# A change to a kernel

A Trainium2 kernel in raw Bass. Each change is traced through the code before it is run; then its result is given, and at the end why.

## The inputs

From the reference program:

~~~python
kernel_name = 'mk_xattn_ffn_d4_seqx_r8_63d3e1'
~~~

The reference program's inputs, by name, type and shape:

~~~text
x: float32 [16, 56, 256]
ctx_512: float32 [16, 1500, 64]
L0_xattn_Wq: float32 [2048, 256]
L0_xattn_w_kc_q: float32 [16, 128, 192]
L0_xattn_w_kc_kv: float32 [16, 128, 64]
L0_xattn_W_qr: float32 [16, 192, 64]
L0_xattn_W_kr: float32 [16, 64, 64]
L0_xattn_Wo: float32 [256, 2048]
L0_ffn_gate_w: float32 [32, 256]
L0_ffn_Wg: float32 [32, 256, 96]
L0_ffn_Wu: float32 [32, 256, 96]
L0_ffn_Wd: float32 [32, 96, 256]
L0_ffn_cWg: float32 [16, 256, 128]
L0_ffn_cWu: float32 [16, 256, 128]
L0_ffn_cWd: float32 [16, 128, 256]
L1_xattn_Wq: float32 [2048, 256]
L1_xattn_w_kc_q: float32 [16, 128, 192]
L1_xattn_w_kc_kv: float32 [16, 128, 64]
L1_xattn_W_qr: float32 [16, 192, 64]
L1_xattn_W_kr: float32 [16, 64, 64]
L1_xattn_Wo: float32 [256, 2048]
L1_ffn_gate_w: float32 [256, 32]
L1_ffn_w_gate: float32 [32, 256, 96]
L1_ffn_w_up: float32 [32, 256, 96]
L1_ffn_w_down: float32 [32, 96, 256]
L2_xattn_Wq: float32 [256, 256]
L2_xattn_Wkv_expand: float32 [512, 64]
L2_xattn_Wout: float32 [256, 256]
L2_ffn_gate_w: float32 [1024, 256]
L2_ffn_up_w: float32 [1024, 256]
L2_ffn_down_w: float32 [256, 1024]
L3_xattn_Wq: float32 [2048, 256]
L3_xattn_w_kc_q: float32 [16, 128, 192]
L3_xattn_w_kc_kv: float32 [16, 128, 64]
L3_xattn_W_qr: float32 [16, 192, 64]
L3_xattn_W_kr: float32 [16, 64, 64]
L3_xattn_Wo: float32 [256, 2048]
L3_ffn_w_gate: float32 [1024, 256]
L3_ffn_w_up: float32 [1024, 256]
L3_ffn_w_down: float32 [256, 1024]
~~~

## The kernel

This version passes the check below. Parts that the changes do not touch are left out, as marked.

~~~python
from contextlib import ExitStack
import concourse.bass as bass
from concourse import mybir
F32 = mybir.dt.float32
F32R = mybir.dt.float32r
BF16 = mybir.dt.bfloat16
U32 = mybir.dt.uint32
ALU = mybir.AluOpType
ACT = mybir.ActivationFunctionType
AX = mybir.AxisListType
B, S, D = 16, 56, 256
T = B * S
NT = T // 128
H = 16
DC = 64
L = 1500
KC = 12
KP = L // KC
HN = T // 2
NB = HN // S
# ... lines 21 to 26 stand in the diff
        self.sem, self.base = sem, 0
    def at(self, n):
        return n + self.base
class Core:
    def __init__(self, nc, ctx):
        self.nc, self.ctx, self.counts = nc, ctx, {}
    def count(self, name):
        if name not in self.counts:
            self.counts[name] = Count(self.ctx.enter_context(self.nc.semaphore(name)))
        return self.counts[name]
def arrays_of(nc, ctx, tag):
    def sb(name, shape, dt=F32):
        return ctx.enter_context(nc.sbuf_tensor(f"{tag}_{name}", shape, dt))
    def ps(name, shape, dt=F32):
        return ctx.enter_context(nc.psum_tensor(f"{tag}_{name}", shape, dt))
    return sb, ps
def start(K, ins):
    nc = K.nc
    loaded = K.count("start_loaded")
    with nc.Block() as block:
        @block.sync
        def _(sp):
            sp.dma_start(K.x[:, :, :], ins["x"].rearrange("(t p) d -> p t d", p=128)).then_inc(loaded.sem, 16)
            sp.dma_start(K.ident[:, :], ins["ident"]).then_inc(loaded.sem, 16)
            sp.dma_start(K.identb[:, :], ins["identb"]).then_inc(loaded.sem, 16)
def finish(K, out):
    nc = K.nc
    stored = K.count("finish_stored")
# ... lines 55 to 59 left out
def rope_keys(K, ins):
    nc = K.nc
    tables, loaded = K.count("rk_tables"), [K.count(f"rk_loaded{u}") for u in range(2)]
    coss, sins, roped, turned, vkept, thigh = (K.count(f"rk_{n}") for n in ("coss", "sins", "roped", "turned", "vkept", "thigh"))
    tlow = K.count("rk_tlow")
    stored_v, stored_t = [K.count(f"rk_stored_v{u}") for u in range(2)], [K.count(f"rk_stored_t{u}") for u in range(2)]
    started = K.count("start_loaded")
    STEPS = B // 2
    HD = DC // 2
    with ExitStack() as ctx:
        sb, ps = arrays_of(nc, ctx, "rk")
        kn = sb("kn", [KP, 2, 2, KC * DC])
        kc, ks = sb("kc", [KP, 2, KC, 2, DC]), sb("ks", [KP, 2, KC, 2, DC])
        cos, sin = sb("cos", [KP, KC * DC]), sb("sin", [KP, KC * DC])
        vn = sb("vn", [KP, 2, 2, KC * DC])
        th, tl = sb("th", [128, 2, L], F32R), sb("tl", [128, 2, L], F32R)
        pt = ps("pt", [128, 2, 3, 512])
        nat = ins["kn"].rearrange("(i t) p n -> p i t n", t=2)
        vdram = K.v_dram.rearrange("(i t) p n -> p i t n", t=2)
# ... lines 79 to 82 left out
            return a.rearrange("p c t d -> p t c d")
        with nc.Block() as block:
            @block.sync
            def _(sp):
# ... lines 87 to 99 stand in the diff
                with eng.Fori(1, STEPS // 2) as j:
                    for u in range(2):
                        step(j * 2 + u, u, j, False)
            @block.gpsimd
# ... lines 104 to 110 stand in the diff
                        for t in range(2):
                            last = nc.gpsimd.tensor_tensor(ks[:, u, :, t, to:to + HD], chunks(kn[:, u])[:, t, :, of:of + HD],
                                                           sin[:, :].rearrange("p (c d) -> p c d", d=DC)[:, :, to:to + HD], ALU.mult)
                        last.then_inc(sins.sem, 1)
                loops(pool, step)
            @block.vector
# ... lines 117 to 123 stand in the diff
                    nc.vector.tensor_tensor(by_batch(kc[:, u]), chunks(kn[:, u]),
                                            cos[:, None, :].to_broadcast([KP, 2, KC * DC]).rearrange("p t (c d) -> p t c d", d=DC), ALU.mult).then_inc(coss.sem, 1)
                    dve.wait_ge(coss.sem, coss.at(i + 1))
                    dve.wait_ge(sins.sem, sins.at((i + 1) * 2))
# ... lines 128 to 134 stand in the diff
                        dve.wait_ge(stored_t[u].sem, stored_t[u].at(j * 32))
                    nc.vector.tensor_tensor(tl[:, u, :].rearrange("p (g n) -> p g n", g=3), pt[:, u, :, 0:4 * KP],
                                            th[:, u, :].bitcast(F32).rearrange("p (g n) -> p g n", g=3), ALU.subtract).then_inc(tlow.sem, 1)
                loops(dve, step)
            @block.tensor
            def _(pe):
                pe.wait_ge(started.sem, started.at(48))
                def step(i, u, j, fresh):
# ... lines 143 to 145 left out
                    for c in range(KC):
                        at = (c % 4) * KP
                        last = nc.tensor.transpose(pt[:, u, c // 4, at:at + KP], kc[:, u, c, :, :].rearrange("p t d -> p (t d)"), K.ident[0:KP, 0:KP])
# ... lines 149 to 151 left out
            def _(act):
                def step(i, u, j, fresh):
                    act.wait_ge(turned.sem, turned.at(i + 1))
                    if not fresh:
# ... lines 156 to 169 stand in the diff
        self.K = K
        self.stat, self.aggr, self.std, self.rstd, self.normed, self.vareps = (K.count(f"ln_{n}") for n in (
            "stat", "aggr", "std", "rstd", "normed", "vareps"))
        sb, _ = arrays_of(K.nc, ctx, f"norm{self.stat.base}")
        self.st, self.mv = sb("st", [128, NT, 6]), sb("mv", [128, NT, 2])
        self.sd, self.rs = sb("sd", [128, NT]), sb("rs", [128, NT])
    def vector(self, dve):
        nc, K = self.K.nc, self.K
# ... lines 178 to 186 left out
        nc.vector.reciprocal(self.rs[:, :], self.sd[:, :]).then_inc(rstd.sem, 1)
        dve.wait_ge(rstd.sem, rstd.at(1))
        for t in range(NT):
            nc.vector.tensor_scalar(K.xn[:, t, :], K.x[:, t, :], self.mv[:, t, 0:1], self.rs[:, t:t + 1],
                                    ALU.subtract, ALU.mult).then_inc(normed.sem, 1)
# ... lines 192 to 197 left out
def layernorm(K, plain, split, norm=True):
    nc = K.nc
    turned, copied, lowed = (K.count(f"ln_{n}") for n in ("turned", "copied", "lowed"))
    copies = plain + split
    with ExitStack() as ctx:
        sb, ps = arrays_of(nc, ctx, f"ln{turned.base}_{K.count('ln_stat').base}")
        tp = ps("tp", [128, NT, 512])
        own = Norm(K, ctx) if norm else None
        with nc.Block() as block:
# ... lines 207 to 225 left out
            def _(pe):
                for t in range(NT if copies else 0):
                    if own is not None:
                        pe.wait_ge(own.normed.sem, own.normed.at(t + 1))
# ... lines 230 to 242 left out
        last = nc.vector.tensor_tensor(K.Al[:, 2 * g + a].rearrange("p c z d -> p z c d"), have[:, a],
                                       K.Ah[:, 2 * g + a].bitcast(F32).rearrange("p c z d -> p z c d"), ALU.subtract)
    return last
FOLD_LOADS = (("wqr", "wkr"), ("kckv", "wo"), ("kcq",), ("wq",))
def fold_weights(K, layer, side):
# ... lines 248 to 250 left out
    return {name: side.enter_context(nc.sbuf_tensor(f"fold{layer}_{name}", shape, F32, side="right")) for name, shape in shapes}
def load_fold_weights(K, ins, layer, weights, sp, k):
    loaded = K.count(f"fold_loaded{layer}")
    for name in FOLD_LOADS[k]:
        dims = " ".join("abcd"[:len(weights[name].shape) - 1])
        sp.dma_start(weights[name][:].rearrange(f"p {dims} -> p ({dims})"), ins[f"{name}{layer}"]).then_inc(loaded.sem, 16)
def fold_mla(K, layer, weights, rope):
    nc = K.nc
    loaded, made, kept = K.count(f"fold_loaded{layer}"), K.count("fold_made"), K.count("fold_kept")
    high = K.count("fold_high")
    with ExitStack() as ctx:
        sb, ps = arrays_of(nc, ctx, f"fold{layer}")
        wqr, wkr, kckv, wo, kcq, wq = (weights[name] for name in ("wqr", "wkr", "kckv", "wo", "kcq", "wq"))
        F = K.F if rope else sb("F", [CQ, H, 2, DC])
        G = sb("G", [128, H, DC])
        bank = ps("bank", [128, 8, 512])
        norm = Norm(K, ctx)
        n_groups = 8 + (H if rope else 8)
        with nc.Block() as block:
            @block.tensor
            def _(pe):
                pe.wait_ge(loaded.sem, loaded.at(96))
# ... lines 273 to 347 left out
def fold_mha(K, ins):
    nc = K.nc
    HD = D // H
    loaded, made, kept = K.count("fold_loaded2"), K.count("fold_made"), K.count("fold_kept")
    high = K.count("fold_high")
    with ExitStack() as ctx:
        sb, ps = arrays_of(nc, ctx, "fold2")
        norm = Norm(K, ctx)
        wq, wk, wv, wout = sb("wq", [HD, H, D]), sb("wk", [HD, H, DC]), sb("wv", [HD, H, DC]), sb("wout", [HD, H, D])
        bank = ps("bank", [128, 8, 512])
# ... lines 358 to 398 left out
def queries(K, qT, ahead=None):
    nc = K.nc
    made, kept = K.count("q_made"), [K.count("q_kept0"), K.count("q_kept1")]
    with ExitStack() as ctx:
        sb, ps = arrays_of(nc, ctx, f"q{made.base}")
        bank = ps("bank", [128, 4, 2, 512])
        with nc.Block() as block:
# ... lines 406 to 410 left out
            def _(dve):
                for a in range(1, H // 2, 2):
                    dve.wait_ge(made.sem, made.at(a + 1))
                    nc.vector.tensor_copy(qT[:, a, :].rearrange("p (n s) -> p n s", n=2), bank[:, a % 4, :, 0:HN]).then_inc(kept[1].sem, 1)
            @block.scalar
            def _(act):
                for a in range(0, H // 2, 2):
                    act.wait_ge(made.sem, made.at(a + 1))
                    nc.scalar.copy(qT[:, a, :].rearrange("p (n s) -> p n s", n=2), bank[:, a % 4, :, 0:HN]).then_inc(kept[0].sem, 1)
# ... lines 420 to 432 left out
def rope_queries(K, ins, qT):
    nc = K.nc
    tabled, big, bigs, roped = (K.count(f"rq_{n}") for n in ("tabled", "big", "bigs", "roped"))
    made, kept = K.count("q_made"), K.count("rq_kept")
    with ExitStack() as ctx:
        sb, ps = arrays_of(nc, ctx, "rq")
# ... lines 439 to 441 left out
        bank = ps("bank", [128, 2, 2, 512])
        out = ps("out", [128, 2, 2, 512])
        with nc.Block() as block:
# ... lines 445 to 471 left out
            def _(dve):
                dve.wait_ge(tabled.sem, tabled.at(16))
                for h in range(H):
                    if h >= 2:
                        dve.wait_ge(roped.sem, roped.at(2 * (h - 1)))
                    for k, (z, t) in enumerate(((0, 0), (0, 3), (1, 1), (1, 2))):
                        dve.wait_ge(big.sem, big.at(2 * h + z + 1))
                        nc.vector.tensor_tensor(prod[:, h % 2, t, :].rearrange("p (n s) -> p n s", n=2), bank[0:CQ, z, :, 0:HN],
                                                tab[:, t, :].rearrange("p (n s) -> p n s", n=2), ALU.mult).then_inc(bigs.sem, 1)
# ... lines 481 to 489 left out
            def _(act):
                for a in range(H // 2):
                    act.wait_ge(made.sem, made.at(2 * a + 2))
                    nc.scalar.copy(qT[:, a, :].rearrange("p (n s) -> p n s", n=2), out[:, a % 2, :, 0:HN]).then_inc(kept.sem, 1)
# ... lines 494 to 498 left out
class Keys:
    def __init__(self, K, layer, side):
        self.K = K
        def sb(name, shape, dt=F32R):
            return side.enter_context(K.nc.sbuf_tensor(f"keys{layer}_{name}", shape, dt, side="right"))
        self.kr, self.kh, self.kl = (sb(n, [128, 2, L]) for n in ("kr", "kh", "kl"))
        self.v = sb("v", [KP, 2, KC, DC], F32)
        self.krld, self.kld, self.vld = ([K.count(f"at_{n}{u}") for u in range(2)] for n in ("krld", "kld", "vld"))
    def half(self, sp, part, rows, b, u, landed):
        for z in range(2):
            sp.dma_start(part[64 * z:64 * z + 64, u, :].bitcast(F32), rows[bass.ds(b, 1), :, :].rearrange("i p n -> p (i n)")).then_inc(landed.sem, 16)
    def load_rounded(self, sp, b, u):
        self.half(sp, self.kr, self.K.th_dram, b, u, self.krld[u])
    def load_keys(self, sp, b, u):
        self.half(sp, self.kh, self.K.th_dram, b, u, self.kld[u])
        self.half(sp, self.kl, self.K.tl_dram, b, u, self.kld[u])
    def load_values(self, sp, b, u):
        sp.dma_start(self.v[:, u, :, :].rearrange("p c d -> p (c d)"),
                     self.K.v_dram[bass.ds(b, 1), :, :].rearrange("i p n -> p (i n)")).then_inc(self.vld[u].sem, 16)
    def load_first(self, sp):
        self.load_rounded(sp, 0, 0)
        self.load_keys(sp, 0, 0)
        self.load_values(sp, 0, 0)
        self.load_rounded(sp, 1, 1)
        self.load_keys(sp, 1, 1)
# ... lines 524 to 554 stand in the diff
            with eng.Fori(1, B // 2 - 1) as j:
                for u in range(2):
                    step(j * 2 + u, u, j)
            for u in range(2):
                step(B - 2 + u, u, B // 2 - 1)
        def early(b, n):
            return isinstance(b, int) and b < n
        def late(b, n):
            return isinstance(b, int) and b >= n
        def of_batch(a, b):
            return a[:, :, bass.ds(b * S, S)]
        def by_head(a):
            return a.rearrange("p (a s) -> p a s", s=S)
        with nc.Block() as block:
            @block.sync
            def _(sp):
                def step(b, u, j):
                    if not early(b, 1) and not late(b, B - 1):
                        sp.wait_ge(scored.sem, scored.at(b * KC))
                        keys.load_keys(sp, b + 1, 1 - u)
                    if not late(b, B - 2):
                        sp.wait_ge(maxed.sem, maxed.at((b + 1) * MP))
                        keys.load_rounded(sp, b + 2, u)
                    if not early(b, 1) and not late(b, B - 1):
                        sp.wait_ge(valued.sem, valued.at(b * KC))
                        keys.load_values(sp, b + 1, 1 - u)
                if not loaded_first:
                    keys.load_first(sp)
# ... lines 583 to 591 stand in the diff
                low(0, 0)
                def step(b, u, j):
                    for i in range(PAIRS):
                        slot = 2 * ((u + i // 2) % 2) + i % 2
                        pool.wait_ge(exped.sem, exped.at(b * KC + 2 * i + 2))
                        if i % 2 == 0 and not (early(b, 1) and i // 2 < 2):
# ... lines 598 to 604 stand in the diff
                            nc.gpsimd.tensor_tensor(pp[:, slot - 1, :, :], pp[:, slot - 1, :, :], pp[:, slot, :, :], ALU.add).then_inc(quaded.sem, 1)
                loops(pool, step)
            @block.tensor
            def _(pe):
# ... lines 609 to 635 stand in the diff
                    part = slice(c * KP, (c + 1) * KP)
                    for z, half in enumerate(halves):
                        nc.tensor.matmul(sc[0:KP, c % 2, z, 0:W], pick[half, :], shift[half, u, :], start=True, stop=False)
                    for z, half in enumerate(halves):
                        nc.tensor.matmul(sc[0:KP, c % 2, z, 0:W], kh[half, u, part], qh[half, u, :], start=False, stop=False)
                    for z, half in enumerate(halves):
                        nc.tensor.matmul(sc[0:KP, c % 2, z, 0:W], kh[half, u, part], ql[half, u, :], start=False, stop=False)
                    for z, half in enumerate(halves):
                        last = nc.tensor.matmul(sc[0:KP, c % 2, z, 0:W], kl[half, u, part], qh[half, u, :], start=False, stop=True)
                    last.then_inc(scored.sem, 1)
                def value(b, u, j, c):
                    if c == 0:
                        pe.wait_ge(vld[u].sem, vld[u].at((j + 1) * 16))
                        if not early(b, 1):
                            pe.wait_ge(kept.sem, kept.at(b))
                    pe.wait_ge(exped.sem, exped.at(b * KC + c + 1))
                    for z in range(2):
                        last = nc.tensor.matmul(cx[64 * z:64 * z + 64, 0, 0:W], v[:, u, c, :], p[:, c % SLOTS, z, :], start=c == 0, stop=c == KC - 1)
                    last.then_inc(valued.sem, 1)
                def total(b, u, i):
                    pe.wait_ge(quaded.sem, quaded.at(b * QUADS + i + 1))
                    for z in range(2):
# ... lines 658 to 709 stand in the diff
                        if not (early(b, 1) and c < SLOTS):
                            act.wait_ge(valued.sem, valued.at(b * KC + c - SLOTS + 1))
# ... lines 712 to 725 stand in the diff
                    nc.vector.tensor_reduce(mx3[:, u, at:at + 1], pm[0:PW, m % 2, 0:MW], AX.X, ALU.max).then_inc(maxread.sem, 1)
                def combine(b, u):
# ... lines 728 to 775 stand in the diff
        kld[u].base += B // 2 * 64
        vld[u].base += B // 2 * 16
def project(K, ahead=None):
    nc = K.nc
    made, added = K.count("pr_made"), K.count("pr_added")
    with ExitStack() as ctx:
        sb, ps = arrays_of(nc, ctx, f"pr{made.base}")
        bank = ps("bank", [128, 4, 512])
# ... lines 784 to 804 left out
def attend_causal(K, ins, qT):
    nc = K.nc
    consts, padded, qcopied, vcopied, scored, masked, topped, shifted, exped, summed, recip, normed, turned, kept, valued, stored = (
        K.count(f"ca_{n}") for n in ("consts", "padded", "qcopied", "vcopied", "scored", "masked", "topped", "shifted", "exped", "summed",
                                     "recip", "normed", "turned", "kept", "valued", "stored"))
    latld = K.count("ca_latld")
    NA, PW, W = H // 4, 2 * S, H // 2 * S
    HALVES = (0, 64)
    with ExitStack() as ctx:
        sb, ps = arrays_of(nc, ctx, "ca")
# ... lines 815 to 820 left out
        sc = ps("sc", [128, 2, 2, 512])
# ... lines 822 to 825 left out
        def by_head(a):
            return a.rearrange("p (a s) -> p a s", s=S)
        with nc.Block() as block:
            @block.sync
            def _(sp):
# ... lines 831 to 834 left out
                for at in HALVES:
                    sp.dma_start(lat[at:at + S, :, at:at + DC], ins["lat"].rearrange("b s d -> s b d")).then_inc(latld.sem, 16)
            @block.gpsimd
            def _(pool):
# ... lines 839 to 843 left out
                def queries_of(b, u):
                    if not is_first(b, 2):
                        pool.wait_ge(scored.sem, scored.at(b - 1))
                    nc.gpsimd.tensor_copy(by_head(q[:, u, :]), qT[:, :, bass.ds(b * S, S)]).then_inc(qcopied.sem, 1)
                    nc.gpsimd.tensor_copy(k[:, u, None, :], latT[:, bass.ds(b, 1), :]).then_inc(qcopied.sem, 1)
                def values_of(b, u):
                    if not is_first(b, 2):
                        pool.wait_ge(valued.sem, valued.at(b - 1))
                    nc.gpsimd.tensor_copy(v[:, u, None, :], lat[:, bass.ds(b, 1), :]).then_inc(vcopied.sem, 1)
# ... lines 853 to 866 left out
            def _(pe):
                pe.wait_ge(padded.sem, padded.at(2))
                def score(b, u):
                    pe.wait_ge(qcopied.sem, qcopied.at(2 * b + 2))
                    if not is_first(b, 2):
                        pe.wait_ge(masked.sem, masked.at(b - 1))
                    for a in range(NA):
                        for z, at in enumerate(HALVES):
                            last = nc.tensor.matmul(sc[0:PW, u, z, a * S:(a + 1) * S], q[at:at + DC, u, a * PW:(a + 1) * PW], k[at:at + DC, u, :],
                                                    start=True, stop=True)
                    last.then_inc(scored.sem, 1)
# ... lines 878 to 884 left out
                def value(b, u):
                    pe.wait_ge(kept.sem, kept.at(b + 1))
                    pe.wait_ge(vcopied.sem, vcopied.at(b + 1))
                    if not is_first(b, 2):
                        pe.wait_ge(stored.sem, stored.at(b - 1))
                    nc.tensor.matmul(cx[:, u, 0:W], v[:, u, :], pT[:, u, :], start=True, stop=True).then_inc(valued.sem, 1)
# ... lines 891 to 911 left out
            def _(dve):
                dve.wait_ge(consts.sem, consts.at(48))
                def front(b, u):
# ... lines 915 to 918 left out
                    rows = sm[:, u, :, :, :].rearrange("p z a s -> p (z a) s")
# ... lines 920 to 968 left out
def route(K, ins, layer, top_k, cw, cws, capacity, ahead=None):
    nc = K.nc
    loaded, scored, shifted, exped = (K.count(f"ro_{n}") for n in ("loaded", "scored", "shifted", "exped"))
    chain, counted = K.count("ro_chain"), K.count("ro_counted")
    W = NT * E
    links = [0]
    with ExitStack() as ctx:
        sb, ps = arrays_of(nc, ctx, f"ro{layer}")
        gw = sb("gw", [128, 2, E])
        names = "sh ex sig score gt eq pre keep sel wsel"
        sh, ex, sig, score, gt, eq, pre, keep, sel, wsel = (sb(n, [128, NT, E]) for n in names.split())
# ... lines 980 to 982 left out
        before = sb("before", [128, 2, 128])
# ... lines 984 to 992 left out
                sp.dma_start(before[:, :, :], ins["before"]).then_inc(loaded.sem, 16)
# ... lines 994 to 1076 left out
        sb, ps = arrays_of(nc, ctx, f"cr{turned.base}")
# ... lines 1078 to 1096 left out
def experts(K, tag, n_experts, width, w_gate, w_up, w_down, cw_rows, ahead=None, beside=None):
# ... lines 1098 to 1104 left out
    G = n_experts // NGR
# ... lines 1106 to 1111 left out
    spread = cw_rows.rearrange("(n e) t -> n e t", e=G)
    parts = [(k, e, max(e * width - k * 128, 0), min((e + 1) * width - k * 128, 128)) for k in range(TG) for e in range(G)
             if e * width < (k + 1) * 128 and (e + 1) * width > k * 128]
    with ExitStack() as ctx:
        sb, ps = arrays_of(nc, ctx, f"ex{tag}")
# ... lines 1117 to 1125 left out
        def halves(a):
# ... lines 1127 to 1137 left out
        def early(m, n):
            return isinstance(m, int) and m < n
# ... lines 1140 to 1296 left out
class Fp8Weights:
    W, PARTS, STEPS = 2048, 24, 9
    def __init__(self, K, side):
        nc = self.nc = K.nc
        self.loaded, self.chain = K.count("fw_loaded"), K.count("fw_chain")
        def sb(name, shape):
            return side.enter_context(nc.sbuf_tensor(f"fw_{name}", shape, F32, side="right"))
        self.part = 3 * self.W // self.PARTS
# ... lines 1305 to 1310 left out
    def quantise(self, dve, m):
# ... lines 1312 to 1317 left out
        part = self.q[:, :, :].rearrange("p k n -> p (k n)")[:, bass.ds(m * self.part, self.part)]
# ... lines 1319 to 1322 left out
    turned, kept = K.count("fw_turned"), [K.count(f"fw_kept{u}") for u in range(2)]
    with ExitStack() as ctx:
        sb, ps = arrays_of(nc, ctx, "fw")
        bank = ps("bank", [128, 8, 512])
# ... lines 1327 to 1357 left out
    I = 1024
# ... lines 1359 to 1362 left out
        sb, ps = arrays_of(nc, ctx, "ff")
# ... lines 1364 to 1469 left out
def load_ternary_weights(K, ins, sp):
    loaded = K.count("tw_loaded")
# ... lines 1472 to 1474 left out
def ffn_ternary_weights(K, ins, gT, uT, dT, ws):
    nc = K.nc
    loaded, chain, rowed, total, ready, turned, kept = (K.count(f"tw_{n}") for n in (
        "loaded", "chain", "rowed", "total", "ready", "turned", "kept"))
    links = [0]
    W = 2048
    with ExitStack() as ctx:
        sb, ps = arrays_of(nc, ctx, "tw")
        w, q = K.ternary_weights, sb("q", [128, 3, W], BF16)
        sums, rws = sb("sums", [128, 3]), sb("rws", [128, 3])
        ones = sb("ones", [128, 128])
        tot = ps("tot", [128, 512])
        bank = ps("bank", [128, 4, 1024], BF16)
# ... lines 1488 to 1531 left out
def ffn_ternary(K, gT, uT, dT, ws):
    nc = K.nc
    I = 1024
# ... lines 1535 to 1538 left out
    with ExitStack() as ctx:
        sb, ps = arrays_of(nc, ctx, "ft")
        xm, xs, xr = sb("xm", [128, NT]), sb("xs", [128, NT]), sb("xr", [128, NT])
        gs, us = sb("gs", [128, NT]), sb("us", [128, NT])
        hm, hs, hr, ds = sb("hm", [128, NT]), sb("hs", [128, NT]), sb("hr", [128, NT]), sb("ds", [128, NT])
# ... lines 1544 to 1648 left out
def mega_kernel(nc, ins, out, stages=None):
    with ExitStack() as ctx:
        K = Core(nc, ctx)
        K.x = ctx.enter_context(nc.sbuf_tensor("x_stream", [128, NT, D], F32))
        K.xn = ctx.enter_context(nc.sbuf_tensor("x_normed", [128, NT, D], F32))
        K.xnT = ctx.enter_context(nc.sbuf_tensor("x_normed_turned", [128, 2, T], F32))
        K.ident = ctx.enter_context(nc.sbuf_tensor("identity", [128, 128], F32))
        K.identb = ctx.enter_context(nc.sbuf_tensor("identity_bf16", [128, 128], BF16))
        K.th_dram = nc.dram_tensor("keys_turned_high", [B, DC, L], F32, kind="Internal").ap()
        K.tl_dram = nc.dram_tensor("keys_turned_low", [B, DC, L], F32, kind="Internal").ap()
        K.v_dram = nc.dram_tensor("keys_roped", [B, KP, KC * DC], F32, kind="Internal").ap()
        K.cw_rows = [nc.dram_tensor(f"choice_{n}", [e, T], F32, kind="Internal").ap() for n, e in enumerate((E, E // 2, E))]
        start(K, ins)
        todo = 8 if stages is None else stages
        K.fold = ExitStack()
        K.fold_weights = fold_weights(K, 0, K.fold)
        rope_keys(K, ins)
        def attention(layer):
            with ExitStack() as own:
                def sb(name, shape):
                    return own.enter_context(nc.sbuf_tensor(f"{name}_{layer}", shape, F32))
                K.Bt = sb("Bt", [128, H // 2, D])
                with ExitStack() as early:
                    qT = early.enter_context(nc.sbuf_tensor(f"qT_{layer}", [128, H // 2, T], F32))
                    with ExitStack() as folded:
                        def fsb(name, shape, dt=F32R):
                            return folded.enter_context(nc.sbuf_tensor(f"{name}_{layer}", shape, dt))
# ... lines 1676 to 1708 left out
        def feed_forward(layer):
# ... lines 1710 to 1715 left out
            with ExitStack() as own:
                def sb(name, shape, dt=F32):
                    return own.enter_context(nc.sbuf_tensor(f"{name}_f{layer}", shape, dt))
# ... lines 1719 to 1748 left out
def kernel(_stages=None, **inputs):
# ... lines 1750 to 1804 left out
    ins = {n: nc.dram_tensor(f"in_{n}", t.shape, _mybir.dt.from_np(t.dtype), kind="ExternalInput").ap() for n, t in put.items()}
# ... lines 1806 to 1809 left out
~~~

## The check

Each version is built for the chip and then run in the instruction-level simulator with its race detector on. The run must end, and the outputs must be finite and agree with the reference within bounds. A version can fail by a data race, a semaphore race, a deadlock, NaN or inf, wrong values, a read of memory that it has not written, or a refusal by the build. The simulator fills memory that was never written with NaN and refuses most reads of bytes that still belong to an earlier tile. The race detector takes semaphore waits and drains, with what follows from them, as order. Queue order serves between TensorE's matmuls and transposes, except in the row-tile case below; on another engine it does not order a compute instruction's write after an earlier compute instruction's read, whatever the distance. It also counts as data races, when nothing orders them, two engines on one PSUM bank and 32-partition quadrant, reads included; two matmuls from different row tiles of one tiling mode into one bank and quadrant; and two Pool instructions in which different Q7 cores both read or both write the same 16 partitions, the cores being counted from each operand's start partition. A wait on an engine's compute instruction covers its earlier compute instructions. Most reads of SBUF or PSUM bytes last written under another tensor's name are refused, padding included.

## Change 1, to the kernel above

~~~diff
--- before.py
+++ after.py
@@ -21,6 +21,7 @@
 CQ = 96
 E = 32
 EPS = 1e-5
+SPLIT = (slice(0, 112), slice(112, KP))
 assert HN <= 512 and KP * KC == L and NT * 128 == T
 class Count:
     def __init__(self, sem):
@@ -87,13 +88,15 @@
                 for n, a in (("cos_n", cos), ("sin_n", sin)):
                     sp.dma_start(a[:, :], ins[n]).then_inc(tables.sem, 16)
                 for u in range(2):
-                    sp.dma_start(kn[:, u, None, :, :], nat[:, u:u + 1, :, :]).then_inc(loaded[u].sem, 16)
+                    for rows in SPLIT:
+                        sp.dma_start(kn[rows, u, None, :, :], nat[rows, u:u + 1, :, :]).then_inc(loaded[u].sem, 16)
                 for k in range(4):
                     load_fold_weights(K, ins, 0, K.fold_weights, sp, k)
                 with sp.Fori(1, STEPS // 2) as j:
                     for u in range(2):
                         sp.wait_ge(roped.sem, roped.at(j * 2 + u - 1))
-                        sp.dma_start(kn[:, u, None, :, :], nat[:, bass.ds(j * 2 + u, 1), :, :]).then_inc(loaded[u].sem, 16)
+                        for rows in SPLIT:
+                            sp.dma_start(kn[rows, u, None, :, :], nat[rows, bass.ds(j * 2 + u, 1), :, :]).then_inc(loaded[u].sem, 16)
             def loops(eng, step):
                 for u in range(2):
                     step(u, u, 0, True)
@@ -104,7 +107,7 @@
             def _(pool):
                 pool.wait_ge(tables.sem, tables.at(32))
                 def step(i, u, j, fresh):
-                    pool.wait_ge(loaded[u].sem, loaded[u].at((j + 1) * 16))
+                    pool.wait_ge(loaded[u].sem, loaded[u].at((j + 1) * 32))
                     if not fresh:
                         pool.wait_ge(roped.sem, roped.at(i - 1))
                     for to, of in ((0, HD), (HD, 0)):
@@ -117,7 +120,7 @@
             def _(dve):
                 dve.wait_ge(tables.sem, tables.at(32))
                 def step(i, u, j, fresh):
-                    dve.wait_ge(loaded[u].sem, loaded[u].at((j + 1) * 16))
+                    dve.wait_ge(loaded[u].sem, loaded[u].at((j + 1) * 32))
                     if not fresh:
                         dve.wait_ge(turned.sem, turned.at(i - 1))
                         dve.wait_ge(vkept.sem, vkept.at(i - 1))
@@ -128,7 +131,7 @@
                     nc.vector.tensor_tensor(kc[:, u], kc[:, u], ks[:, u], ALU.add).then_inc(roped.sem, 1)
                     dve.wait_ge(roped.sem, roped.at(i + 1))
                     if not fresh:
-                        dve.wait_ge(stored_v[u].sem, stored_v[u].at(j * 16))
+                        dve.wait_ge(stored_v[u].sem, stored_v[u].at(j * 32))
                     nc.vector.tensor_copy(chunks(vn[:, u]), by_batch(kc[:, u])).then_inc(vkept.sem, 1)
                     dve.wait_ge(thigh.sem, thigh.at(i + 1))
                     if not fresh:
@@ -156,14 +159,15 @@
                         act.wait_ge(stored_t[u].sem, stored_t[u].at(j * 32))
                     nc.scalar.copy(th[:, u, :].rearrange("p (g n) -> p g n", g=3), pt[:, u, :, 0:4 * KP]).then_inc(thigh.sem, 1)
                     act.wait_ge(vkept.sem, vkept.at(i + 1))
-                    act.dma_start(vdram[:, bass.ds(i, 1), :, :], vn[:, u, None, :, :]).then_inc(stored_v[u].sem, 16)
+                    for rows in SPLIT:
+                        act.dma_start(vdram[rows, bass.ds(i, 1), :, :], vn[rows, u, None, :, :]).then_inc(stored_v[u].sem, 16)
                     act.wait_ge(thigh.sem, thigh.at(i + 1))
                     act.dma_start(hdram[:, bass.ds(i, 1), :], th[:, u, None, :].bitcast(F32)).then_inc(stored_t[u].sem, 16)
                     act.wait_ge(tlow.sem, tlow.at(i + 1))
                     act.dma_start(ldram[:, bass.ds(i, 1), :], tl[:, u, None, :].bitcast(F32)).then_inc(stored_t[u].sem, 16)
                 loops(act, step)
                 for u in range(2):
-                    act.wait_ge(stored_v[u].sem, stored_v[u].at(STEPS // 2 * 16))
+                    act.wait_ge(stored_v[u].sem, stored_v[u].at(STEPS // 2 * 32))
                     act.wait_ge(stored_t[u].sem, stored_t[u].at(STEPS // 2 * 32))
 class Norm:
     def __init__(self, K, ctx):
@@ -524,31 +528,35 @@
         self.load_values(sp, 1, 1)
 def attend(K, layer, qT, keys, loaded_first):
     nc = K.nc
-    names = ("const", "qhigh", "qlow", "scored", "exped", "valued", "paired", "quaded", "dened", "kept", "freed", "maxed", "maxread",
+    names = ("const", "qround", "qhigh", "qlow", "scored", "exped", "valued", "paired", "quaded", "dened", "kept", "freed", "maxed", "maxread",
              "maxcomb", "rowed", "shifts", "recip")
-    (const, qhigh, qlow, scored, exped, valued, paired, quaded, dened, kept, freed, maxed, maxread, maxcomb, rowed, shifts, recip) = (
+    (const, qround, qhigh, qlow, scored, exped, valued, paired, quaded, dened, kept, freed, maxed, maxread, maxcomb, rowed, shifts, recip) = (
         K.count(f"at_{n}") for n in names)
+    cleared = K.count("at_cleared")
     kr, kh, kl, v, krld, kld, vld = keys.kr, keys.kh, keys.kl, keys.v, keys.krld, keys.kld, keys.vld
     W = H // 2 * S
     NP, PW = 4, 2 * S
     NM, MW = 3, L // 3
     MP = 2 * NP * NM
     PAIRS, SLOTS, QUADS = KC // 2, 6, KC // 4
+    LAG = 2
     AHEAD = 4
-    PARTS = 4
+    PARTS = (slice(0, 3 * S), slice(3 * S, 6 * S), slice(6 * S, W))
     assert W <= 512 and NP * PW == W and AHEAD + 4 * (PAIRS - 1) == MP
     with ExitStack() as ctx:
         sb, ps = arrays_of(nc, ctx, f"at{layer}")
-        qh, ql = sb("qh", [128, 2, W], F32R), sb("ql", [128, 2, W], F32R)
+        qr, qh, ql = sb("qr", [128, 2, W], F32R), sb("qh", [128, 2, W], F32R), sb("ql", [128, 2, W], F32R)
         p = sb("p", [KP, SLOTS, 2, W])
         pp = sb("pp", [KP, 4, 2, W])
         mx3, mx = sb("mx3", [PW, 2, MP]), sb("mx", [PW, 2, 2 * NP])
         shift, pick = sb("shift", [128, 2, W], F32R), sb("pick", [128, KP], F32R)
+        own = sb("own", [64 + NP, NP])
         ones = sb("ones", [KP, DC])
         cs, rden = sb("cs", [128, 2, 2, W]), sb("rden", [128, W])
         sc = ps("sc", [128, 2, 2, 512])
         cx = ps("cx", [128, 2, 512])
         pm = ps("pm", [128, 2, 512])
+        row = sc[0:64 + NP, 1, :, W:W + S]
         def loops(eng, step):
             for u in range(2):
                 step(u, u, 0)
@@ -583,9 +591,14 @@
                 loops(sp, step)
             @block.gpsimd
             def _(pool):
-                for n, (part, value) in enumerate(((shift[:, :, :], 0.0), (pick[:, :], 0.0), (pick[0:1, :], 1.0), (pick[64:65, :], 1.0), (ones[:, :].bitcast(F32R), 1.0))):
+                for n, (part, value) in enumerate(((shift[:, :, :], 0.0), (pick[:, :], 0.0), (pick[0:NP, :], 1.0), (pick[64:64 + NP, :], 1.0),
+                                                   (ones[:, :].bitcast(F32R), 1.0), (own[:, :].bitcast(F32R), 0.0))):
                     nc.gpsimd.memset(part.bitcast(F32), value).then_inc(const.sem, 1)
                     pool.wait_ge(const.sem, const.at(n + 1))
+                for z in range(2):
+                    rows = slice(64 * z, 64 * z + NP)
+                    nc.gpsimd.tensor_copy(own[rows, :], K.ident[rows, 64 * z:64 * z + NP]).then_inc(const.sem, 1)
+                    pool.wait_ge(const.sem, const.at(7 + z))
                 def low(b, u):
                     nc.gpsimd.tensor_tensor(by_head(ql[:, u, :]), of_batch(qT, b), by_head(qh[:, u, :].bitcast(F32)), ALU.subtract).then_inc(qlow.sem, 1)
                 pool.wait_ge(qhigh.sem, qhigh.at(1))
@@ -598,7 +611,7 @@
                             pool.wait_ge(dened.sem, dened.at(b * QUADS + i // 2 - 1))
                         nc.gpsimd.tensor_tensor(pp[:, slot, :, :], p[:, 2 * i % SLOTS, :, :], p[:, (2 * i + 1) % SLOTS, :, :],
                                                 ALU.add).then_inc(paired.sem, 1)
-                        if i == 0 and not late(b, B - 1):
+                        if i == 1 and not late(b, B - 1):
                             low(b + 1, 1 - u)
                         if i % 2:
                             pool.wait_ge(paired.sem, paired.at(b * PAIRS + i + 1))
@@ -609,27 +622,25 @@
                 def piece(b, u, j, m):
                     if m == 0:
                         pe.wait_ge(krld[u].sem, krld[u].at((j + 1) * 32))
-                        pe.wait_ge(qhigh.sem, qhigh.at(b + 1))
-                        if not early(b, 1):
-                            pe.wait_ge(shifts.sem, shifts.at(b * 2))
-                    if m >= 2:
+                        pe.wait_ge(qround.sem, qround.at(b + 1))
+                    if not (early(b, 1) and m < 2):
                         pe.wait_ge(maxread.sem, maxread.at(b * MP + m - 1))
                     z, a, n = m % 2, m // 2 // NM, m // 2 % NM
                     half = slice(64 * z, 64 * z + 64)
-                    nc.tensor.matmul(pm[0:PW, m % 2, 0:MW], qh[half, u, a * PW:(a + 1) * PW], kr[half, u, n * MW:(n + 1) * MW],
+                    nc.tensor.matmul(pm[0:PW, m % 2, 0:MW], qr[half, u, a * PW:(a + 1) * PW], kr[half, u, n * MW:(n + 1) * MW],
                                      start=True, stop=True).then_inc(maxed.sem, 1)
                 def rows(b, u):
                     pe.wait_ge(maxcomb.sem, maxcomb.at(b + 1))
                     for z in range(2):
-                        for a in range(NP):
-                            last = nc.tensor.matmul(pm[64 * z:64 * z + 1, z, a * PW:(a + 1) * PW], mx[:, u, z * NP + a:z * NP + a + 1],
-                                                    K.ident[0:PW, 0:PW], start=True, stop=True)
+                        for n in range(2):
+                            last = nc.tensor.matmul(sc[64 * z:64 * z + NP, 1, n, W:W + S], mx[:, u, z * NP:(z + 1) * NP],
+                                                    K.ident[0:PW, n * S:(n + 1) * S], start=True, stop=True)
                     last.then_inc(rowed.sem, 1)
                 def score(b, u, j, c):
                     if c == 0:
                         pe.wait_ge(kld[u].sem, kld[u].at((j + 1) * 64))
                         pe.wait_ge(qlow.sem, qlow.at(b + 1))
-                        pe.wait_ge(shifts.sem, shifts.at((b + 1) * 2))
+                        pe.wait_ge(shifts.sem, shifts.at(b + 1))
                     if not (early(b, 1) and c < 2):
                         pe.wait_ge(exped.sem, exped.at(b * KC + c - 1))
                     halves = (slice(0, 64), slice(64, 128))
@@ -658,52 +669,57 @@
                         last = nc.tensor.matmul(cx[64 * z:64 * z + 64, 1, 0:W], ones[:, :], pp[:, 2 * ((u + i) % 2), z, :],
                                                 start=i == 0, stop=i == QUADS - 1)
                     last.then_inc(dened.sem, 1)
+                def values(b, u, j, i):
+                    for y in range(2):
+                        value(b, u, j, 2 * i + y)
                 for m in range(MP):
                     piece(0, 0, 0, m)
+                pe.wait_ge(cleared.sem, cleared.at(1))
                 rows(0, 0)
-                pe.wait_ge(const.sem, const.at(5))
+                pe.wait_ge(const.sem, const.at(8))
                 for m in range(AHEAD):
                     piece(1, 1, 0, m)
-                score(0, 0, 0, 0)
-                score(0, 0, 0, 1)
                 def step(b, u, j):
-                    if not early(b, 1):
-                        total(b - 1, 1 - u, QUADS - 1)
-                    for i in range(PAIRS - 1):
+                    for i in range(PAIRS):
+                        def pieces(slot):
+                            if slot < 2 * (PAIRS - 1) and not late(b, B - 1):
+                                for m in range(2):
+                                    piece(b + 1, 1 - u, j + u, AHEAD + 2 * slot + m)
+                            if slot >= 2 * (PAIRS - 1) and not late(b, B - 2):
+                                for m in range(2):
+                                    piece(b + 2, u, j + 1, 2 * slot + m - 4 * (PAIRS - 1))
+                        pieces(2 * i)
                         for y in range(2):
-                            if not late(b, B - 1):
-                                for m in range(2):
-                                    piece(b + 1, 1 - u, j + u, AHEAD + 4 * i + 2 * y + m)
-                            score(b, u, j, 2 * i + 2 + y)
-                        for y in range(2):
-                            value(b, u, j, 2 * i + y)
-                        if i == 3:
+                            score(b, u, j, 2 * i + y)
+                        pieces(2 * i + 1)
+                        if i == PAIRS - 1 and not late(b, B - 1):
+                            rows(b + 1, 1 - u)
+                        if i >= LAG:
+                            values(b, u, j, i - LAG)
+                        elif not early(b, 1):
+                            values(b - 1, 1 - u, j + u - 1, i - LAG + PAIRS)
+                            total(b - 1, 1 - u, i + 1)
+                        if i == PAIRS - LAG:
                             total(b, u, 0)
-                    if not late(b, B - 1):
-                        rows(b + 1, 1 - u)
-                    total(b, u, 1)
-                    for y in range(2):
-                        value(b, u, j, KC - 2 + y)
-                    if not late(b, B - 2):
-                        for m in range(AHEAD):
-                            piece(b + 2, u, j + 1, m)
-                    if not late(b, B - 1):
-                        for y in range(2):
-                            score(b + 1, 1 - u, j + u, y)
-                    else:
-                        total(b, u, QUADS - 1)
                 loops(pe, step)
+                for i in range(LAG):
+                    values(B - 1, 1, B // 2 - 1, PAIRS - LAG + i)
+                    total(B - 1, 1, i + 1)
             @block.scalar
             def _(act):
+                def rounded(b, u):
+                    nc.scalar.copy(by_head(qr[:, u, :]), of_batch(qT, b)).then_inc(qround.sem, 1)
                 def high(b, u):
                     nc.scalar.copy(by_head(qh[:, u, :]), of_batch(qT, b)).then_inc(qhigh.sem, 1)
                 def keep(b, u):
+                    act.wait_ge(valued.sem, valued.at((b + 1) * KC))
                     act.wait_ge(dened.sem, dened.at((b + 1) * QUADS))
                     if not early(b, 2):
                         act.wait_ge(freed.sem, freed.at(b - 1))
                     nc.scalar.copy(cs[:, u, :, :], cx[:, :, 0:W]).then_inc(kept.sem, 1)
+                rounded(0, 0)
+                rounded(1, 1)
                 high(0, 0)
-                high(1, 1)
                 def step(b, u, j):
                     for c in range(KC):
                         act.wait_ge(scored.sem, scored.at(b * KC + c + 1))
@@ -712,14 +728,17 @@
                             lag_b, lag_c = (b, c - SLOTS) if c >= SLOTS else (b - 1, c - SLOTS + KC)
                             act.wait_ge(paired.sem, paired.at(lag_b * PAIRS + lag_c // 2 + 1))
                         nc.scalar.activation(p[:, c % SLOTS, :, :], sc[0:KP, c % 2, :, 0:W], ACT.Exp).then_inc(exped.sem, 1)
-                        if c == 1 and not early(b, 1):
+                        if c == 1 and not late(b, B - 1):
+                            high(b + 1, 1 - u)
+                        if c == 3 and not early(b, 1):
                             keep(b - 1, 1 - u)
-                    if not late(b, B - 2):
-                        high(b + 2, u)
+                        if c == 5 and not late(b, B - 2):
+                            rounded(b + 2, u)
                 loops(act, step)
                 keep(B - 1, 1)
             @block.vector
             def _(dve):
+                nc.vector.memset(row, 0.0).then_inc(cleared.sem, 1)
                 def maximum(b, u, m):
                     dve.wait_ge(maxed.sem, maxed.at(b * MP + m + 1))
                     at = m % 2 * (NP * NM) + m // 2
@@ -728,48 +747,56 @@
                     dve.wait_ge(maxread.sem, maxread.at((b + 1) * MP))
                     nc.vector.tensor_reduce(mx[:, u, :], mx3[:, u, :].rearrange("p (a m) -> p a m", m=NM), AX.X, ALU.max,
                                             negate=True).then_inc(maxcomb.sem, 1)
+                def spread(b, u):
                     if early(b, 1):
-                        dve.wait_ge(const.sem, const.at(5))
+                        dve.wait_ge(const.sem, const.at(8))
                     dve.wait_ge(rowed.sem, rowed.at(b + 1))
-                    for z in range(2):
-                        nc.vector.tensor_copy(shift[64 * z:64 * z + 1, u, :], pm[64 * z:64 * z + 1, z, 0:W]).then_inc(shifts.sem, 1)
+                    shape = [64 + NP, NP, 2, S]
+                    nc.vector.tensor_tensor(shift[0:64 + NP, u, :].rearrange("p (a i s) -> p a i s", a=NP, i=2),
+                                            row[:, None, :, :].to_broadcast(shape), own[:, :, None, None].to_broadcast(shape),
+                                            ALU.mult).then_inc(shifts.sem, 1)
                 def invert(b, u, n):
                     if n == 0:
                         dve.wait_ge(kept.sem, kept.at(b + 1))
                         if not early(b, 1):
                             dve.wait_ge(freed.sem, freed.at(b))
-                    part = slice(n * PW, (n + 1) * PW)
-                    nc.vector.reciprocal(rden[:, part], cs[:, u, 1, part]).then_inc(recip.sem, 1)
+                    nc.vector.reciprocal(rden[:, PARTS[n]], cs[:, u, 1, PARTS[n]]).then_inc(recip.sem, 1)
                 def normalize(b, u):
-                    dve.wait_ge(recip.sem, recip.at((b + 1) * PARTS))
+                    dve.wait_ge(recip.sem, recip.at((b + 1) * len(PARTS)))
                     nc.vector.tensor_tensor(of_batch(K.cT, b), by_head(cs[:, u, 0, :]), by_head(rden[:, :]), ALU.mult).then_inc(freed.sem, 1)
                 for m in range(MP):
                     maximum(0, 0, m)
                 combine(0, 0)
+                spread(0, 0)
                 for m in range(AHEAD):
                     maximum(1, 1, m)
                 def step(b, u, j):
-                    for i in range(PAIRS - 1):
-                        if not late(b, B - 1):
+                    for i in range(PAIRS):
+                        if i < PAIRS - 1 and not late(b, B - 1):
                             for m in range(4):
                                 maximum(b + 1, 1 - u, AHEAD + 4 * i + m)
-                        if not early(b, 1):
-                            if i < PARTS:
-                                invert(b - 1, 1 - u, i)
-                            else:
-                                normalize(b - 1, 1 - u)
-                    if not late(b, B - 1):
-                        combine(b + 1, 1 - u)
-                    if not late(b, B - 2):
-                        for m in range(AHEAD):
-                            maximum(b + 2, u, m)
+                        if i == 0 and not early(b, 2):
+                            normalize(b - 2, u)
+                        if i >= LAG and i < LAG + len(PARTS) and not early(b, 1):
+                            invert(b - 1, 1 - u, i - LAG)
+                        if i == PAIRS - 2 and not late(b, B - 1):
+                            combine(b + 1, 1 - u)
+                        if i == PAIRS - 1 and not late(b, B - 2):
+                            for m in range(2):
+                                maximum(b + 2, u, m)
+                        if i == PAIRS - 1 and not late(b, B - 1):
+                            spread(b + 1, 1 - u)
+                        if i == PAIRS - 1 and not late(b, B - 2):
+                            for m in range(2, 4):
+                                maximum(b + 2, u, m)
                 loops(dve, step)
-                for n in range(PARTS):
+                normalize(B - 2, 0)
+                for n in range(len(PARTS)):
                     invert(B - 1, 1, n)
                 normalize(B - 1, 1)
-    for c, n in ((const, 5), (qhigh, B), (qlow, B), (scored, B * KC), (exped, B * KC), (valued, B * KC), (paired, B * PAIRS), (quaded, B * QUADS),
-                 (dened, B * QUADS), (kept, B), (freed, B), (maxed, B * MP), (maxread, B * MP), (maxcomb, B), (rowed, B), (shifts, 2 * B),
-                 (recip, PARTS * B)):
+    for c, n in ((const, 8), (cleared, 1), (qround, B), (qhigh, B), (qlow, B), (scored, B * KC), (exped, B * KC), (valued, B * KC), (paired, B * PAIRS),
+                 (quaded, B * QUADS), (dened, B * QUADS), (kept, B), (freed, B), (maxed, B * MP), (maxread, B * MP), (maxcomb, B), (rowed, B),
+                 (shifts, B), (recip, len(PARTS) * B)):
         c.base += n
     for u in range(2):
         krld[u].base += B // 2 * 32
~~~

### Trace

1. Hunks in order.
- `SPLIT` = rows 0:112 and 112:125.
- `rope_keys`: `kn` loads and `vn` stores become two DMAs each; `loaded` and `stored_v` thresholds go from 16 to 32 per trip.
- `attend` setup: new counts `qround` and `cleared`, new tensors `qr` and `own`, `LAG = 2`, `PARTS` as three slices, and `row = sc[0:68, 1, :, 448:504]`.
- Pool: more memsets, two copies into `own`, and `low` moved to i == 1.
- PE: `piece` reads `qr`; `rows` writes `sc` slot 1 instead of `pm`; values lag by two pairs.
- ACT: `rounded` and `high` are split, and `keep` moves to c == 3.
- DVE: `row` memset, `spread`, later invert and normalize.
- Base bumps follow.

2. Do the split DMAs balance? Each trip of u issues two increments of 16 on `loaded[u]`, and readers wait `(j + 1) * 32`, the full total for both. The next load waits `roped`, so the two trips do not mix on one semaphore. For `stored_v[u]`, trip j waits `j * 32`; at the end `4 * 32` matches 4 trips of 2 DMAs. Slices of 112 and 13 rows cover KP = 125. This part closes.

3. Is `own` right? The memsets give `const` 1 to 6 and the copies give 7 and 8, each followed by a wait. `own[64:68]` takes `ident[64:68, 64:68]`, a 4x4 identity. PE and DVE wait `const.at(8)`, and the base adds 8. The whole [68, 4] is written before it is read.

4. Are the `spread` operands legal? `row` is [68, 2, 56], broadcast to [68, 4, 2, 56]; `own` is broadcast likewise; the output is 448 columns viewed as 4 x 2 x 56. There is one PSUM input and one SBUF input, all starting at partition 0. The memset by DVE fills partitions 4:64 of `row`, so no unwritten bytes are read, and `cleared` orders the first `rows` after it. Columns 448:504 lie outside the scores' 0:448. The product puts head pair a's negated maximum on partition a and zero elsewhere, which `pick` with ones on 4 partitions sums. The values are sound.

5. Do the pieces add up? At step b, slots 0 to 9 give m = 4 + 2·slot, reaching 4 + 18 + 1 = 23. Slots 10 and 11 give m = 0..3 for b+2. DVE takes m = 4..23 over i = 0..4, combines at i == 4, then takes 0, 1, spreads, and takes 2, 3. PE issues piece m = 2, 3 of b+2 before `rows(b + 1)`. Piece 3 waits for the maximum of m = 1, which DVE does before `spread`. There is no cycle here.

6. Do the lagged values hang? At i = 2, `value(b, c=0)` waits `kept.at(b)`. ACT runs `keep(b - 1)` after exp c = 3, waiting for values and totals of b-1 that PE issues at i = 0 and 1. Score 5 needs exp 3, already issued before `keep`. exp(c) needs `valued` of c - 6, pair i - 3, issued at PE trip i - 1. Pool i = 4 waits `dened` for `total(b, 0)`, issued at PE i = 4, and that needs only pairs 0 and 1. After the loop, values for pairs 4 and 5 and totals 1 and 2 are flushed before the final `keep` is satisfied. No deadlock appears.

7. Is `low(b + 1)` after `high(b + 1)`? Pool at i = 1 waits `exped.at(b * 12 + 4)`, that is exp c = 3, and `high` sits after exp c = 1 on ACT. A wait on the later instruction covers it. `rounded(b + 2, u)` overwrites `qr[u]` at c == 5, whose last readers, the pieces of b, precede the scores of b on PE; exp has waited for those scores. `ql[1 - u]` and `qh[1 - u]` were last read by the scores of b-1. These close.

8. Does `normalize` collide with later `cs` or `rden` writes? `normalize(b - 2)` at i = 0 comes before `invert(b - 1)`, which waits `freed.at(b - 1)`, the count that normalize gives. `keep(b - 1)` waits `freed.at(b - 2)`. Both hold.

9. Who else uses the banks of `sc` slot 1 when `rows` writes them? `sc[:, 1, n, :]` is a whole 2 KiB bank for each n. Scores of odd c write it at 0:W, and ACT reads `sc[0:KP, c % 2, :, 0:W]` for odd c. Take b = 0, i = 5 on PE: score 10 and score 11, `pieces(11)`, then `rows(1, 1)`. Score 11 waits `exped.at(10)`, that is exp c = 9. exp c = 11 waits `scored.at(12)`, so it starts only after score 11 completes, and it reads both slot 1 banks over partitions 0:125.

10. Does `rows(1, 1)` wait for that exp? Its wait is `maxcomb.at(2)`. DVE's combine waits `maxread.at(48)`, fed by pieces. Earlier DVE waits reach ACT only through `kept`, at c == 3. `pieces(11)` waits `maxread` of m = 0 and 1 of b+2; piece m = 0 waits `qround.at(3)`, issued by ACT after exp c = 5. Nothing requires `exped` = 12. The first such wait, in `value` c = 11 or the next step's score 1, is issued later on PE.

11. So the matmuls into `sc[64z:64z+4, 1, n, 448:504]`, quadrants 0 and 2, are unordered with ACT's exp c = 11 read of the same banks and quadrants. The Trainium skill's "PSUM — Partial Sum Buffer" page says that collisions go by bank and quadrant, and that disjoint columns do not help.

12. Does DVE add another? `spread(b + 1)` reads `row` in the same two banks after `rowed`, with no wait on `exped` for c = 11. That is a second unordered pair, ACT read against DVE read. The other side is safe: score c = 0 of b+1 waits `shifts.at(b + 2)`, so score 1 cannot overtake the spread. The same unordered pairs recur for b = 0 to 14.

13. Weighing: counts, shapes, values and progress hold. The missing order between exp c = 11 and `rows(b + 1)` stands on every schedule as far as semaphores go, and is met first at b = 0 of the first attention. The forecast is a PSUM bank race, PE write against ACT read, with the DVE read in `spread` behind it.

Verdict before the run: it fails with a data race (chance of passing: 4 in 100).

### Result

The version failed with a data race.

~~~text
PsumBankConflict: PSUM bank conflict (core 0): Activation READ(at0_sc) and the earlier PE WRITE(at0_sc) both use PSUM bank 2, partitions 0-31, and nothing orders them: the earlier instruction is PE instruction #805 and engine Activation is only synchronized with PE instructions through #802.
Prior Instruction I-2024 :  PE Matmult wait:S[at_maxcomb]>=2 out=[dt.float32@at0_sc_set+1472:[[2048, 4], [1, 56]]] in=[dt.float32@identity_set:[[128, 112], [1, 56]], dt.float32@at0_mx_set+8:[[16, 112], [1, 4]]] start_tensor_calc=True stop_tensor_calc=True tile_size=(128, 32) tile_position=(0, 0) 
Current Instruction I-3301 : ACT Activation wait:S[at_paired]>=3 out=[dt.float32@at0_p_set+4480:[[5376, 125], [1, 896]]] in=[dt.float32@at0_sc_set+1024:[[2048, 125], [512, 2], [1, 448]], 0, 1, 0] func=ActivationFunctionType.Exp  update:S[at_exped]++1
~~~

## Trying a fix

Steps 9 to 12 found it: I-2024 (PE #805, `at_maxcomb` >= 2) is a `rows(1, 1)` matmul, I-3301 the `Exp` reading `at0_sc` bank 2; Activation covers PE only through #802. A wait before `rows` must cover exp c = 11; `spread` inherits it through `rowed`.

~~~diff
--- before.py
+++ after.py
@@ -694,4 +694,5 @@
                         pieces(2 * i + 1)
                         if i == PAIRS - 1 and not late(b, B - 1):
+                            pe.wait_ge(exped.sem, exped.at((b + 1) * KC))
                             rows(b + 1, 1 - u)
                         if i >= LAG:
~~~

The wait puts `rows(b + 1)` after every exp of b, and `rowed` passes that order to `spread`. The new risk is a deadlock, but exp c = 11 needs score 11, `valued` through c = 5 and `paired` pair 2, all reachable from work PE issued earlier. Score 1 of b + 1 already follows `shifts`. No count or space changes. What remains is a second fault the race stopped the run from reaching. Chance of passing: 85 in 100.

The patched version passed the check.

The run confirms the missing wait as the fault and that the added wait brings no deadlock; it ran in the simulator, not on a chip. The patch cures the fault: `rows(b + 1)` now follows every exp of b, and `spread` follows through `rowed`. It gives up the overlap of exp c = 11 with `rows` and with the values that PE issues behind it. `rows(0, 0)` needs no such wait, since no exp of that block precedes it.

## Why change 1 failed

Two engines on one PSUM bank and 32-partition quadrant need an order between them, reads included and disjoint columns too. That is the check's rule and the Trainium skill's "PSUM — Partial Sum Buffer" page says the same of the chip. Before the change `rows` wrote `pm`, which ACT does not read. A chip would be at risk too: the page reports `PSUM_COLLISION`, status 1004 and wrong data when such accesses overlap. Whether they overlap in time was not run.

The trace in hindsight. Steps 9 to 11 decided it, naming the reported pair, batch and columns. Step 10 has a false sentence, "Earlier DVE waits reach ACT only through `kept`". DVE's `maxed` waits also reach ACT, through PE's `qround` and `exped` waits. Before `rows(1, 1)` they carry at most `exped` 8, and PE's own wait in score 11 carries 10, so exp c = 11 stays uncovered and the conclusion stands. Step 12's second pair, `spread` reading those banks beside exp c = 11, is real by the code but unreported. The patched version lacks it. It also ran to its end with right values, which bears out the progress claims of steps 5 and 6 for that version; the failing run stopped too early to show them.

To carry over. When a small result is moved into spare columns of a PSUM bank that another engine still reads or writes, check that waits, directly or through a chain, order that engine's accesses of the bank and quadrant against the new write, and against the readers of the new result too.
